# A change to a kernel

A Trainium2 kernel in raw Bass. Each change is traced through the code before it is run; then its result is given, and at the end why.

## The inputs

The reference program's inputs, by name, type and shape:

~~~text
x: float32 [8, 256, 128]
ctx_1024: float32 [8, 64, 128]
mask_BxSxS2_bk0: bool [8, 256, 64]
L0_xattn_ln1_g: float32 [128]
L0_xattn_ln1_b: float32 [128]
L0_xattn_ln2_g: float32 [128]
L0_xattn_ln2_b: float32 [128]
L0_xattn_ln3_g: float32 [128]
L0_xattn_ln3_b: float32 [128]
L0_xattn_a1_wq: float32 [128, 128]
L0_xattn_a1_wk: float32 [128, 128]
L0_xattn_a1_wv: float32 [128, 128]
L0_xattn_a1_wo: float32 [128, 128]
L0_xattn_a1_bo: float32 [128]
L0_xattn_a2_wq: float32 [128, 128]
L0_xattn_a2_wk: float32 [128, 128]
L0_xattn_a2_wv: float32 [128, 128]
L0_xattn_a2_wo: float32 [128, 128]
L0_xattn_a2_bo: float32 [128]
L0_xattn_ff_w1: float32 [128, 1024]
L0_xattn_ff_b1: float32 [1024]
L0_xattn_ff_w2: float32 [512, 128]
L0_xattn_ff_b2: float32 [128]
L0_xattn_d_q1: float32 [1]
L0_xattn_d_k1: float32 [1]
L0_xattn_d_v1: float32 [1]
L0_xattn_d_w1: float32 [1]
L0_xattn_d_q2: float32 [1]
L0_xattn_d_k2: float32 [1]
L0_xattn_d_v2: float32 [1]
L0_xattn_d_w2: float32 [1]
L1_xattn_qn_w: float32 [128]
L1_xattn_qn_b: float32 [128]
L1_xattn_cn_w: float32 [128]
L1_xattn_cn_b: float32 [128]
L1_xattn_n2_w: float32 [128]
L1_xattn_n2_b: float32 [128]
L1_xattn_q_w: float32 [128, 128]
L1_xattn_kv_w: float32 [128, 256]
L1_xattn_proj_w: float32 [128, 128]
L1_xattn_proj_b: float32 [128]
L1_xattn_fc1_w: float32 [128, 512]
L1_xattn_fc1_b: float32 [512]
L1_xattn_fc2_w: float32 [512, 128]
L1_xattn_fc2_b: float32 [128]
L2_xattn_W_qkv: float32 [384, 128]
L2_xattn_b_qkv: float32 [384]
L2_xattn_W_o: float32 [128, 128]
L2_xattn_b_o: float32 [128]
L2_xattn_ln_gamma: float32 [128]
L2_xattn_ln_beta: float32 [128]
L3_xattn_sa_wq: float32 [128, 128]
L3_xattn_sa_bq: float32 [128]
L3_xattn_sa_wk: float32 [128, 128]
L3_xattn_sa_bk: float32 [128]
L3_xattn_sa_wv: float32 [128, 128]
L3_xattn_sa_bv: float32 [128]
L3_xattn_sa_wo: float32 [128, 128]
L3_xattn_sa_bo: float32 [128]
L3_xattn_ca_wq: float32 [128, 128]
L3_xattn_ca_bq: float32 [128]
L3_xattn_ca_wk: float32 [128, 128]
L3_xattn_ca_bk: float32 [128]
L3_xattn_ca_wv: float32 [128, 128]
L3_xattn_ca_bv: float32 [128]
L3_xattn_ca_wo: float32 [128, 128]
L3_xattn_ca_bo: float32 [128]
L3_xattn_ln1_g: float32 [128]
L3_xattn_ln1_b: float32 [128]
L3_xattn_ln2_g: float32 [128]
L3_xattn_ln2_b: float32 [128]
L3_xattn_ln3_g: float32 [128]
L3_xattn_ln3_b: float32 [128]
L3_xattn_router_w: float32 [128, 8]
L3_xattn_router_b: float32 [8]
L3_xattn_e_w1: float32 [8, 128, 512]
L3_xattn_e_b1: float32 [8, 512]
L3_xattn_e_w2: float32 [8, 512, 128]
L3_xattn_e_b2: float32 [8, 128]
~~~

## The kernel

This version passes the check below. Parts that the changes do not touch are left out, as marked.

~~~python
from collections import Counter
from contextlib import ExitStack
import numpy as np
import concourse.bass as bass
from concourse import mybir
F32 = mybir.dt.float32
BF16 = mybir.dt.bfloat16
F16 = mybir.dt.float16
U8 = mybir.dt.uint8
I8 = mybir.dt.int8
ALU = mybir.AluOpType
ACT = mybir.ActivationFunctionType
AX = mybir.AxisListType
P = 128
NBATCH = 8
SEQ = 256
CTX = 64
D = 128
H = 16
DH = D // H
QUADS = 4
# ... lines 22 to 24 left out
SCALE = float(DH) ** -0.5
# ... lines 26 to 31 left out
NCHUNK = NBATCH * SEQ // CHUNK
class Attention:
    def __init__(self, name, over_self, causal=False, masked=False, norm="pre", bias=True):
        self.name, self.over_self, self.causal, self.masked = name, over_self, causal, masked
        self.norm, self.bias = norm, bias
        self.keys = SEQ if over_self else CTX
        self.last = 4
        self.lo, self.hi = 1, 3
        self.shape()
        self.units = NBATCH * self.per_batch
        self.steps = 2 * self.per_batch
        self.table, n, m, s = {}, 0, 0, 0
        for p in range(self.first, self.last + 1):
            for t in range(self.steps):
                for j, items in enumerate(self.rounds[t % self.per_batch]):
                    kinds = [kind[0] for kind, _ in items if 0 <= self.batch(p, t, kind[0]) < NBATCH]
                    if kinds:
                        self.table[p, t, j] = (n, m, s)
                        n, m = n + 1, m + sum(self.parts[kind] for kind in kinds)
                        s += bool(set(kinds) & set("QK")) and not self.quant
# ... lines 52 to 56 left out
    def batch(self, p, t, kind):
        return 2 * p + (t - self.delay.get(kind, 0)) // self.per_batch + self.ahead[kind]
# ... lines 59 to 63 left out
    def round(self, p, t, j):
        if t < 0:
            p, t = p - 1, t + self.steps
        if j >= len(self.rounds[t % self.per_batch]):
            return None
        if isinstance(p, int):
            at = self.table.get((p, t, j))
            return at and (self.ordinal(at[0]), *at[1:], at[0] % 2)
        at = self.table[self.lo, t, j]
        return (*(a + g * (p - self.lo) for a, g in zip(at, self.growth)), at[0] % 2)
    def rounds_before(self, p, t):
        if t < 0:
            p, t = p - 1, t + self.steps
        if isinstance(p, int):
            return 1 + self.ordinal(max((at[0] for key, at in self.table.items() if key < (p, t, 0)), default=-1))
        t = next(x for x in range(t, self.steps) if self.rounds[x % self.per_batch])
        return self.round(p, t, 0)[0]
# ... lines 81 to 106 left out
class QuantAttention(Attention):
    quant = True
    lag = 4
    ahead = {"Q": 1, "K": 1, "V": 1, "T": 2, "N": 2, "C": 1, "G": -1, "O": -1, "M": 0}
    parts = {"Q": 1, "K": 1, "V": 1, "T": 0, "G": 0}
    def shape(self):
        self.heads = UNIT // self.keys
        self.per_batch = 2 * H // self.heads
        if self.over_self:
# ... lines 116 to 121 stand in the diff
        if not self.over_self:
            self.delay["V"] = 1
        self.norm_step = 4 if self.over_self else 0
        self.norm_end = 5 if self.over_self else 0
        self.first = -1 if self.over_self else -2
class FloatAttention(Attention):
    quant = False
    heads = QUADS
    per_batch = QUADS
    ahead = {"Q": 1, "K": 1, "V": 1, "T": 2, "N": 2, "C": 1, "G": -2, "O": -1, "D": -2, "M": 0}
    delay = {}
    parts = {"Q": 0, "K": 1, "V": 0, "T": 0, "G": 0}
    def shape(self):
        q, q2 = (("Q0", 0), ("Q1", 256)), (("Q2", 0), ("Q3", 256))
        k, k2 = (("K0", 0), ("K1", 256)), (("K2", 0), ("K3", 256))
        v, g, turn = (("V", 0),), (("G", 0),), (("T", 0),)
# ... lines 138 to 174 left out
STEPS = ["q1", "k1", "v1", "w1", "q2", "k2", "v2", "w2"]
def counts(layer):
    if isinstance(layer, FeedForward):
        n = NCHUNK * layer.tiles
        c = dict(bn=NBATCH, stats=NBATCH, eps_added=NBATCH, rstd=NBATCH, z=NBATCH, x_based=NBATCH,
                 chunk_turned=NCHUNK, chunk_hT=NCHUNK, up=n, act=n, down=n if layer.experts > 1 else NCHUNK,
                 taken=NCHUNK * layer.experts)
        if layer.norm == "post":
            c["x_scaled"] = NBATCH
        if layer.gated:
            c["gated"] = n
        if layer.experts > 1:
            c.update(hT_part=2 * NCHUNK, u_hi=n // 4, split=n, chain=NCHUNK * layer.chain, routed=NCHUNK * 3, route_exp=NCHUNK * 2, logits=NCHUNK * 3)
        return c
    n = layer.units
    c = dict(round_done=layer.total[0], round_free=layer.total[0], part=layer.total[1], hi_part=layer.total[2],
             bn=NBATCH, stats=NBATCH, eps_added=NBATCH, rstd=NBATCH, z=NBATCH, x_based=NBATCH, context_out=NBATCH)
    if layer.norm == "post":
        c["x_scaled"] = NBATCH
    if layer.norm == "none":
        for name in ("bn", "stats", "eps_added"):
            del c[name]
    if layer.quant:
        c.update(scored=n, maxed=n, exped=n, raw_sum=n // 2, summed=n // 2, normed=n, turned=n, landed=n, valued=n,
# ... lines 199 to 205 stand in the diff
             exped=banks, valued=NBATCH * layer.value_steps, den_ready=NBATCH, context_ready=NBATCH)
    if layer.over_self:
        c["keyed"] = 4 * NBATCH
    else:
        c.update(staged=NBATCH, staged_v=NBATCH, ctx_done=6, ctx_hi=4, ctx_part=4, ctx_keyed=4, ctx_free=6)
        if layer.masked:
            c["staged_m"] = NBATCH
    return c
TOTAL, BASE = Counter(), []
for _layer in LAYERS:
    BASE.append(Counter(TOTAL))
    for _name, _count in counts(_layer).items():
# ... lines 218 to 228 left out
def live(index, count=NBATCH):
    return not isinstance(index, int) or 0 <= index < count
def wait(eng, sem, value):
    if not isinstance(value, int) or value > 0:
        eng.wait_ge(sem, value)
def wait_apart(eng, sem, value, order):
    eng.wait_ge(sem, value)
    if not isinstance(value, int):
        eng.sem_inc(order, 1)
def build(nc, ins, out):
    with ExitStack() as ctx:
        def sb(name, shape, dtype=F32):
            return ctx.enter_context(nc.sbuf_tensor("sb_" + name, shape, dtype))
        def bank(name, cols=512):
            return ctx.enter_context(nc.psum_tensor("ps_" + name, [P, cols], F32))
        X = sb("X", [P, NBATCH, 2, D])
# ... lines 245 to 251 left out
        inv_steps = sb("inv_steps", [P, len(STEPS)])
# ... lines 253 to 267 left out
        ctxT = sb("ctxT", [P, NBATCH, 2, CTX])
        ctx_rows = sb("ctx_rows", [P, 4, D])
        ctxN = sb("ctxN", [P, NBATCH, 2, CTX])
        mask_u8 = sb("mask_u8", [P, NBATCH, 2, CTX], U8)
        mask_b = sb("mask_b", [P, NBATCH, 2, CTX], BF16)
        maskT_u8 = sb("maskT_u8", [P, NBATCH, SEQ], U8)
        maskT_b = sb("maskT_b", [P, NBATCH, SEQ], BF16)
# ... lines 275 to 294 left out
        mask_in = sb("mask_in", [P, 2, 2, CTX], BF16)
        maskT_in = sb("maskT_in", [P, 2, SEQ], BF16)
        hi_part = sb("hi_part", [P, 2, 512], F16)
        QS = sb("QS", [P, 2, QUADS, SEQ], F16)
        KS = sb("KS", [P, 2, 512], F16)
        q8 = sb("q8", [P, 2, 512], I8)
# ... lines 301 to 308 left out
        VC16 = sb("VC16", [P, 2, H // 2, 32], F16)
# ... lines 310 to 337 left out
        SC = [bank("scores0", UNIT), bank("scores1", UNIT)]
        TP = [bank("turned0"), bank("turned1")]
        CO = bank("context")
        RD = bank("rounds")
        S = {n: ctx.enter_context(nc.semaphore("s_" + n)) for n in SEMAPHORES}
        loaded = {n: ctx.enter_context(nc.semaphore("s_load_" + n)) for n in LOAD_ORDER}
        dve_order = ctx.enter_context(nc.semaphore("s_dve_order"))
        pool_order = ctx.enter_context(nc.semaphore("s_pool_order"))
# ... lines 346 to 363 left out
        RDS = {True: [RD, RD], False: [RD, TP[1]]}
# ... lines 365 to 374 left out
        LOADS = {
# ... lines 376 to 380 left out
            "x_rest": [(X[:, 2:NBATCH, :, :], x_in[:, 2:NBATCH])],
# ... lines 382 to 395 left out
        N_LOADS = {k: 16 * len(v) for k, v in LOADS.items()}
# ... lines 397 to 399 left out
        def _(sp):
# ... lines 401 to 404 left out
            with sp.Fori(0, NBATCH // 2) as i:
# ... lines 406 to 409 left out
            sp.wait_ge(fin["stored"], 16 * NBATCH)
        @block.tensor
        def _(pe):
            def quant_scores(L, B, p, t):
                n, u, b = L.steps * p + t, t % L.per_batch, t // L.per_batch % 2
                if not live(n, L.units):
                    return
                wait(pe, S["exped"], B["exped"] + n - 1)
# ... lines 418 to 423 stand in the diff
                    group = slice(32 * (u % 4), 32 * (u % 4) + 32)
                    for h in (0, 512):
                        last = pe.matmul(dst[:, h:h + 512], QS[group, b, 0, tile:tile + P], KBD[group, b, h:h + 512],
                                         start=True, stop=True)
                else:
                    for g in range(2):
                        group = slice(64 * g, 64 * g + 64)
                        last = pe.matmul(dst[:, 512 * g:512 * g + 512], QS[group, b, 0, tile:tile + P],
                                         KBD[group, b, 0:8 * CTX], start=True, stop=True)
                last.then_inc(S["scored"], 1)
            def quant_turn(L, B, p, t):
                t -= L.lag
                n, ring = L.steps * p + t, t % 4
                if not live(n, L.units):
                    return
                made = "normed" if L.over_self else "rounded"
# ... lines 440 to 443 left out
                    last = pe.transpose(dst[:, P * k:P * k + P], E16[:, ring, P * k:P * k + P], ident16[:, :])
                last.then_inc(S["turned"], 1)
            def quant_values(L, B, p, t):
                t -= L.lag + 1
                n, u, b = L.steps * p + t, t % L.per_batch, t // L.per_batch % 2
                if not live(n, L.units):
                    return
# ... lines 451 to 456 stand in the diff
                        c = 256 * g + P * j
                        value = V16[:, b, j, 4 * g + u % 4, :] if L.over_self else VC16[:, b, 2 * g + j, :]
                        last = pe.matmul(CO[32 * g:32 * g + 32, at:at + P], value, src[:, c:c + P],
                                         start=(j == 0 and (u % 4 == 0 or not L.over_self)),
                                         stop=(j == 1 and (u % 4 == 3 or not L.over_self)), skip_group_check=True)
                last.then_inc(S["valued"], 1)
            def query_scores(L, B, p, t, k):
                n, u, b = L.steps * p + t, t % QUADS, t // QUADS % 2
                if not live(n, L.units):
                    return
                if u % 2 == 0 and k == 0:
                    wait(pe, S["round_free"], B["round_free"] + L.rounds_before(p, t - 2))
                if L.over_self and u % 2 == 0 and k == 0:
                    wait(pe, S["keyed"], B["keyed"] + 4 * L.batch(p, t, "M") + u + 2)
                if not L.over_self and u == 0 and k == 0:
                    wait(pe, S["staged"], B["staged"] + L.batch(p, t, "M") + 1)
                    if L.masked:
                        wait(pe, S["staged_m"], B["staged_m"] + L.batch(p, t, "M") + 1)
# ... lines 475 to 477 left out
                if not L.over_self:
                    for i in range(2):
                        last = pe.matmul(dst[:, 256 * i:256 * i + 256], QS[:, b, u, P * i:P * i + P],
                                         K_IN[:, b, 256 * u:256 * u + 256], start=(i == 0), stop=not L.masked,
                                         skip_group_check=True)
                    if L.masked:
                        last = pe.matmul(dst.rearrange("p (i g k) -> p i g k", i=2, g=4), ident_b[:, :],
                                         mask_in[:, b, :, None, :].to_broadcast([P, 2, 4, CTX]), start=False,
                                         stop=True, skip_group_check=True)
                else:
                    keys = KBD[:, b, UNIT * u:UNIT * u + UNIT].rearrange("p (g k) -> p g k", g=4)
                    i, heads, kn = (0, slice(0, 4), P) if k == 0 else (1, slice(2 * k - 2, 2 * k), SEQ)
                    view = dst.rearrange("p (g k) -> p g k", k=kn)
                    pe.matmul(view, QS[:, b, u, P * i:P * i + P], keys[:, heads, 0:kn], start=True, stop=False,
# ... lines 492 to 496 left out
            def turn_max(L, B, p, t):
                n, ring = L.steps * p + t - 1, (t - 1) % 2
                if not live(n, L.units):
# ... lines 500 to 508 left out
            def key_scores(L, B, p, t, k):
                n, u, b, ring = L.steps * p + t - 2, (t - 2) % QUADS, (t - 2) // QUADS % 2, (t - 2) % 2
                if not live(n, L.units):
# ... lines 512 to 514 left out
                q, less = QS[:, b, u, :], max_in[:, ring, :]
# ... lines 516 to 544 left out
            def values(L, B, p, t, kt):
                def products(value, ones, src, at, width, start, stop):
                    for g in range(4):
                        pe.matmul(CO[32 * g:32 * g + 32, at:at + width], value(g), src(g), start=start, stop=stop,
                                  skip_group_check=True)
                    for g in range(4):
                        last = pe.matmul(CO[32 * g:32 * g + 32, SEQ + at:SEQ + at + width], ones, src(g), start=False,
                                         stop=stop, skip_group_check=True)
                    return last
                if L.over_self:
# ... lines 555 to 559 left out
                    if u == 0 and kt == 0:
                        wait(pe, S["context_out"], B["context_out"] + L.batch(p, t - 3, "M"))
# ... lines 562 to 568 left out
                    last.then_inc(S["valued"], 1)
# ... lines 570 to 580 left out
                last.then_inc(S["valued"], 1)
# ... lines 582 to 592 left out
            def round_of(L, B, p, t, j):
                at = L.round(p, t, j)
# ... lines 595 to 598 left out
                wait(pe, S["round_free"], B["round_free"] + at[0] - (0 if L.quant or after_hT else 1))
                bank = RDS[L.quant][at[3]]
                items = [x for x in L.rounds[t % L.per_batch][j] if live(L.batch(p, t, x[0][0]))]
# ... lines 602 to 713 left out
            def experts(L, B):
# ... lines 715 to 718 left out
                def up(c, k):
                    n, e, at = L.tiles * c + k, k // 4, P * (k % 4)
# ... lines 721 to 728 left out
                def down(c, k):
# ... lines 730 to 733 left out
                    at = D * (k % 4)
# ... lines 735 to 801 left out
        def _(act):
            def hi(L, B, p, t, j):
                at = L.round(p, t, j)
                if at is None:
                    return
                items = [x for x in L.rounds[t % L.per_batch][j] if x[0][0] in "QK" and live(L.batch(p, t, x[0][0]))]
                if not items:
                    return
                r, _, _, h = at
                src = RDS[False][h]
                act.wait_ge(S["round_done"], B["round_done"] + r + 1)
                for kind, c in items:
                    which, quad, layer = "QK".index(kind[0]), int(kind[1]), STACKED.index(L.name)
# ... lines 815 to 819 left out
            def quant_exps(L, B, p, t):
                n, ring = L.steps * p + t, t % 4
                if not live(n, L.units):
# ... lines 823 to 825 left out
                used = "normed" if L.over_self else "rounded"
                wait(act, S[used], B[used] + n - 3)
                for h in range(L.heads if L.over_self else BIASED):
                    head = slice(L.keys * h, L.keys * h + L.keys)
# ... lines 830 to 832 left out
                if not L.over_self:
                    act.wait_ge(S["subbed"], B["subbed"] + n + 1)
                    rest = E[:, ring, CTX * BIASED:]
                    last = act.activation(rest, rest, ACT.Exp, scale=scale)
                last.then_inc(S["exped"], 1)
            def land_max(L, B, p, t):
                n, ring = L.steps * p + t - 1, (t - 1) % 2
                if not live(n, L.units):
# ... lines 841 to 843 left out
                act.activation(max_in[:, ring, :], TP[0][:, :].bitcast(BF16)[:, 0:SEQ], ACT.Copy)\
                   .then_inc(S["max_landed"], 1)
            def exps(L, B, p, t, banks):
                n, u, b = L.steps * p + t - 2, (t - 2) % QUADS, (t - 2) // QUADS % 2
                if not live(n, L.units):
                    return
                for k in banks:
                    act.wait_ge(S["scored_t"], B["scored_t"] + L.banks * n + k + 1)
                    if L.over_self:
                        dst = PT[:, (t - 2) % 2, 512 * k:512 * k + 512]
                        if k == 0:
                            wait(act, S["valued"], B["valued"] + n - 1)
                    else:
                        dst = PT[:, b, 512 * u:512 * u + 512]
                        if u == 0:
                            wait(act, S["valued"], B["valued"] + 2 * (L.batch(p, t - 2, "M") - 1))
                    act.activation(dst, SK[(L.banks * (t - 2) + k) % 2], ACT.Exp).then_inc(S["exped"], 1)
            def take_raw_context(L, B, p, t):
                batch, b = L.batch(p, t, "O"), L.batch(0, t, "O") % 2
                if t % QUADS != L.take_step or not live(batch):
                    return
                act.wait_ge(S["valued"], B["valued"] + L.value_steps * (batch + 1))
                act.activation(raw_context[:, b, :], CO[:, :], ACT.Copy).then_inc(S["context_out"], 1)
            def stage(L, B, p, t):
                batch, b = L.batch(p, t, "C"), L.batch(0, t, "C") % 2
                if t % QUADS == 2 and live(batch) and L.masked:
                    wait(act, S["scored_t"], B["scored_t"] + QUADS * (batch - 1))
                    act.activation(mask_in[:, b, :, :], mask_b[:, batch, :, :], ACT.Copy)
                    act.activation(maskT_in[:, b, :], maskT_b[:, batch, :], ACT.Copy).then_inc(S["staged_m"], 1)
                batch, b = L.batch(p, t, "M"), L.batch(0, t, "M") % 2
                if t % QUADS == 0 and live(batch):
                    wait(act, S["valued"], B["valued"] + 2 * (batch - 1))
                    if isinstance(batch, int) and batch == 0:
                        act.wait_ge(S["ctx_free"], B["ctx_free"] + 6)
                    act.activation(VC32[:, b, :, :], VCTX[:, batch, :, :], ACT.Copy).then_inc(S["staged_v"], 1)
# ... lines 879 to 886 left out
            def round_off(L, B, p, t):
                n, ring = L.steps * p + t - 2, (t - 2) % 4
                if not live(n, L.units) or L.over_self or not L.quant:
# ... lines 890 to 892 left out
                act.activation(E16[:, ring, :], E[:, ring, :], ACT.Copy, bias=HALF).then_inc(S["rounded"], 1)
            def quant_take_context(L, B, p, t):
                if (t - L.lag - 1) % L.per_batch:
                    return
                batch, b = L.batch(p, t, "O"), L.batch(0, t, "O") % 2
                if not live(batch):
                    return
# ... lines 900 to 910 stand in the diff
                    return
                def float_body(p):
                    for t in range(L.steps):
                        if L.over_self:
                            take_raw_context(L, B, p, t)
                            exps(L, B, p, t, [0])
                            hi(L, B, p, t - 1, 1)
# ... lines 918 to 930 left out
                wait(act, S["round_free"], B["round_free"])
                wait(act, S["turned"], B["turned"])
                wait(act, S["rounded"], B["rounded"])
# ... lines 934 to 949 left out
            def experts(L, B):
                banks = (*SQ, *SK)
                for s in ("scored_t", "valued"):
# ... lines 953 to 976 left out
        def _(dve):
# ... lines 978 to 1001 left out
            def quant_maxima(L, B, p, t):
                n, ring = L.steps * p + t, t % 4
                if not live(n, L.units):
# ... lines 1005 to 1012 left out
                if not L.over_self:
                    wait(dve, S["rounded"], B["rounded"] + n - 3)
                    dve.tensor_tensor(E[:, ring, CTX * BIASED:].rearrange("p (h k) -> p h k", k=CTX), src[:, BIASED:, :],
                                      neg_raw[:, ring, BIASED:, None].to_broadcast([P, H - BIASED, CTX]),
                                      ALU.subtract).then_inc(S["subbed"], 1)
            def maxima(L, B, p, t, banks):
                n, ring = L.steps * p + t, t % 2
                if not live(n, L.units):
# ... lines 1021 to 1023 left out
                for k in banks:
                    dve.wait_ge(S["scored"], B["scored"] + L.banks * n + k + 1)
                    src = SQ[(L.banks * t + k) % 2]
                    if not L.over_self:
                        dst, src = neg_quad[:, ring, :, :].rearrange("p i g -> p (i g)"), \
                            src.rearrange("p (h k) -> p h k", k=CTX)
                    elif k == 0:
# ... lines 1031 to 1034 left out
            def invert_sums(L, B, p, t):
                n, pair, ring = L.steps * p + t - 2, L.steps // 2 * p + (t - 2) // 2, slice((t - 2) % 4, (t - 2) % 4 + 2)
                if t % 2 or not live(n, L.units):
# ... lines 1038 to 1040 left out
                if not L.over_self:
                    dve.tensor_reduce(row_sum[:, ring, BIASED:], E[:, ring, CTX * BIASED:].rearrange(
                        "p r (h k) -> p r h k", k=CTX), AX.X, ALU.add).then_inc(S["row_summed"], 1)
                    dve.wait_ge(S["row_summed"], B["row_summed"] + pair + 1)
# ... lines 1045 to 1049 left out
            def take_context(L, B, p, t):
                batch, b = L.batch(p, t, "D"), L.batch(0, t, "D") % 2
                if t % QUADS or not live(batch):
# ... lines 1053 to 1058 left out
            def quant_land(L, B, p, t):
                t -= L.lag
                n, ring = L.steps * p + t, t % 2
                if not live(n, L.units):
                    return
                wait(dve, S["valued"], B["valued"] + n - 1)
# ... lines 1065 to 1067 left out
            def round_of(L, B, p, t, j):
                at = L.round(p, t, j)
                if at is None:
                    return
                r, m, s, h = at
                bank = RDS[L.quant][h]
                items = [x for x in L.rounds[t % L.per_batch][j] if live(L.batch(p, t, x[0][0]))]
                done = [0]
                def part(ins):
                    done[0] += 1
                    ins.then_inc(S["part"], 1)
                    dve.wait_ge(S["part"], B["part"] + m + done[0])
                dve.wait_ge(S["round_done"], B["round_done"] + r + 1)
                if not L.quant and any(kind[0] in "QK" for kind, _ in items):
                    dve.wait_ge(S["hi_part"], B["hi_part"] + s + 1)
                if L.quant and items[0][0] == "Q0":
                    int_items(L, B, bank, items, p, t, h, m).then_inc(S["round_free"], 1)
                    return
                for kind, c in items:
                    b, batch = L.batch(0, t, kind[0]) % 2, L.batch(p, t, kind[0])
                    if kind == "T":
                        dst, src = hT[:, b, :], bank[:, c:c + SEQ]
                        if L.norm == "none":
                            last = dve.tensor_copy(dst, src)
                        else:
                            last = dve.tensor_scalar(dst, src, col(L.name + "_g"), col(L.name + "_b"), ALU.mult, ALU.add)
                    elif kind == "G":
                        dve.wait_ge(S["x_based"], B["x_based"] + batch + 1)
# ... lines 1096 to 1114 stand in the diff
                which, quad, layer = "QK".index(kind[0]), int(kind[1]), STACKED.index(L.name)
                dst = KS[:, h, c:c + SEQ] if which else QS[:, b, quad, :]
                if which:
                    wait(dve, S["keyed"], B["keyed"] + 2 * (2 * batch + quad // 2))
                if not L.bias:
                    last = dve.tensor_tensor(dst, bank[:, c:c + SEQ], hi_part[:, h, c:c + SEQ], ALU.subtract)
                else:
                    last = dve.scalar_tensor_tensor(dst, bank[:, c:c + SEQ], stack_bias[:, layer, which, quad:quad + 1],
# ... lines 1123 to 1125 left out
                part(last)
                for g in range(2):
                    slot = SEQ * (4 * quad + g)
                    last = dve.tensor_scalar(KBD[:, b, slot:slot + SEQ], dst, in_quad[:, g:g + 1], None, ALU.mult)
                return last
            def value_item(L, bank, c0, b, h, part):
                n = SEQ if L.over_self else P
# ... lines 1133 to 1139 stand in the diff
                    dst = bass.AP(V16.tensor, V16[:, b, 0, 0, 0].offset, [V16.ap[0], [4 * 32, 8], [32 + DH, 4], [1, DH]])
                    return dve.tensor_copy(dst, src.rearrange("p (x i c) -> p x i c", i=4, c=DH))
                if L.over_self:
                    dst = V32[:, b, :, :, :].rearrange("p t (g i) c -> p t g i c", g=4)
                    src = src.rearrange("p (t g c) -> p t g c", t=2, g=4)
                    for t in range(2):
                        for i in range(4):
# ... lines 1147 to 1159 stand in the diff
                    wait(dve, S["scored_t"], B["scored_t"] + QUADS * (batch - 1))
                    if isinstance(batch, int) and batch == 0:
                        dve.wait_ge(S["ctx_keyed"], B["ctx_keyed"] + 4)
                        dve.wait_ge(S["ctx_free"], B["ctx_free"] + 4)
                    dve.tensor_copy(K_IN[:, b, :], KCTX[:, batch, :]).then_inc(S["staged"], 1)
            def context_keys(L, B):
                layer = STACKED.index(L.name)
                for i, src in enumerate((*SQ, *SK)):
# ... lines 1168 to 1178 left out
                    for g in range(2):
                        block = KCTX[:, :, CTX * (4 * i + g):CTX * (4 * i + g) + CTX]
                        last = dve.tensor_scalar(block, dst.rearrange("p (b k) -> p b k", b=NBATCH), in_quad[:, g:g + 1],
                                                 None, ALU.mult)
                    last.then_inc(S["ctx_free"], 1)
            def context_values(L, B):
                halves = [slice(0, CTX), slice(CTX, 2 * CTX)]
                bias = row(L.name + "_v").rearrange("p (g c) -> p g c", g=4) if L.bias else None
                dve.wait_ge(values_cleared, 1)
                for half, bank in enumerate((TP[0], CO)):
                    dve.wait_ge(S["ctx_done"], B["ctx_done"] + 5 + half)
                    for x in range(4):
                        dst = VCTX[:, 4 * half + x, :, :].rearrange("p (g j) c -> p g j c", g=4)
                        src = bank[:, P * x:P * x + P].rearrange("p (g c) -> p g c", g=4)
                        for i in range(4):
                            rows_, c = halves[i % 2], slice(DH * i, DH * i + DH)
                            if L.bias:
                                last = dve.tensor_tensor(dst[rows_, :, i // 2, c], src[rows_, :, c], bias[rows_, :, c],
                                                         ALU.add)
                            else:
                                last = dve.tensor_copy(dst[rows_, :, i // 2, c], src[rows_, :, c])
                    last.then_inc(S["ctx_free"], 1)
            def quant_step(L, p, t):
                i, o = LAYERS.index(L), t % L.per_batch
                B, batch, b = BASE[i], L.batch(p, t, "N"), L.batch(0, t, "N") % 2
                normed = live(batch) if L.name == "a1" else live(batch - 2, NBATCH - 2)
                NB = B
                if isinstance(batch, int) and NBATCH <= batch < NBATCH + 2:
                    normed, NB, batch = True, BASE[i + 1], batch - NBATCH
# ... lines 1208 to 1214 left out
                for j in range(len(L.rounds[t % L.per_batch])):
# ... lines 1216 to 1219 left out
            def attention(L, B, after):
                if L.quant:
                    L.run_quant(dve, quant_step)
                    return
                wait(dve, S["round_free"], B["round_free"])
                wait(dve, S["taken"], B["taken"])
                if not L.over_self:
                    for s in ("scored_t", "staged", "staged_v", "valued"):
                        wait(dve, S[s], B[s])
                def head(p, t):
                    if isinstance(p, int) and p == L.last and t == 0:
                        dve.wait_ge(S["round_free"], B["round_free"] + L.rounds_before(p, -2))
                        head_norms(*after)
                def float_body(p):
                    for t in range(L.steps):
                        batch, b = L.batch(p, t, "N"), L.batch(0, t, "N") % 2
                        norm = t % QUADS == L.norm_step and live(batch) and not (isinstance(batch, int) and batch < 2)
# ... lines 1237 to 1261 left out
            def feed_forward(L, B, after):
                wait(dve, S["round_free"], B["round_free"])
# ... lines 1264 to 1468 left out
            def setup_float(part):
                link, n = float_link, float_links
                if part == 0:
# ... lines 1472 to 1480 left out
                    for u in range(QUADS):
                        last = dve.memset(quad_ones[:, u, DH * u:DH * u + DH], 1.0)
                    link(last)
                    link(dve.memset(pair_ones[:, :, :], 0.0))
                    for i in range(4):
                        last = dve.memset(pair_ones[CTX * (i % 2):CTX * (i % 2) + CTX, i // 2, DH * i:DH * i + DH],
                                          1.0)
                    link(last)
                if part == 1:
# ... lines 1490 to 1495 left out
                if part == 2:
                    link(dve.tensor_copy(head_sel[:, :, :], max_rows[:, :, None].to_broadcast([P, QUADS, P])))
                    link(dve.tensor_copy(pair_sel[:, :, :].rearrange("p a (b k) -> p (a b) k", b=2),
                                         max_rows[:, :, None].to_broadcast([P, QUADS, CTX])))
# ... lines 1500 to 1508 left out
                if part == 3:
                    dve.wait_ge(setup_t, 1)
                    for i in range(2):
                        last = dve.tensor_scalar(ctxN[:, :, i, :], CO[:, :].rearrange("p (b k) -> p b k", b=NBATCH),
# ... lines 1513 to 1530 left out
        def _(pool):
            def inverse_std(B, batch, b, stats="stats", eps="eps_added", sems=S):
                wait_apart(pool, sems[stats], B[stats] + batch + 1, pool_order)
# ... lines 1534 to 1536 left out
            def base(L, B, batch, b):
                wait_apart(pool, S["z"], B["z"] + batch + 1, pool_order)
                x = X[:, batch, :, :]
                if L.norm == "post":
                    pool.tensor_tensor(x, z[:, b, :, :], row(L.name + "_g")[:, None, :].to_broadcast([P, 2, D]),
                                       ALU.mult).then_inc(S["x_scaled"], 1)
                    wait_apart(pool, S["x_scaled"], B["x_scaled"] + batch + 1, pool_order)
# ... lines 1544 to 1548 left out
            def split_max(L, B, p, t):
                n, ring = L.steps * p + t, t % 2
                if not live(n, L.units):
                    return
                wait_apart(pool, S["maxed"], B["maxed"] + L.banks * (n + 1), pool_order)
                if live(n - 2, L.units):
                    wait_apart(pool, S["max_turned"], B["max_turned"] + n - 1, pool_order)
                hi, lo = max_parts[:, ring, :, 0:QUADS], max_parts[:, ring, :, QUADS:2 * QUADS]
                pool.tensor_copy(hi, neg_quad[:, ring, :, :]).then_inc(S["max_hi"], 1)
                wait_apart(pool, S["max_hi"], B["max_hi"] + n + 1, pool_order)
                pool.tensor_tensor(lo, neg_quad[:, ring, :, :], hi, ALU.subtract).then_inc(S["max_split"], 1)
            def normalise(L, B, p, t):
                n, pair, ring = L.steps * p + t - 2, L.steps // 2 * p + (t - 2) // 2, (t - 2) % 4
                if not live(n, L.units):
                    return
                wait_apart(pool, S["summed"], B["summed"] + pair + 1, pool_order)
                if L.over_self:
                    if live(n - 4, L.units):
                        wait_apart(pool, S["turned"], B["turned"] + n - 3, pool_order)
# ... lines 1568 to 1570 left out
                else:
                    e = E[:, ring, :].rearrange("p (h k) -> p h k", h=H)
                    last = pool.tensor_tensor(e, e, inv_sum[:, ring, :, None].to_broadcast([P, H, CTX]), ALU.mult)
                last.then_inc(S["normed"], 1)
            def keys(L, B, p, t):
                if t % L.per_batch:
                    return
                batch, b = L.batch(p, t, "K"), L.batch(0, t, "K") % 2
# ... lines 1579 to 1585 stand in the diff
                                              slots[:, j:j + 1], 0.0, ALU.mult, ALU.add)
                last.then_inc(S["keyed"], 1)
            def context_keys(L, B):
                for i in range(QUADS):
                    pool.wait_ge(S["ctx_part"], B["ctx_part"] + i + 1)
                    for g in range(2, 4):
                        block = KCTX[:, :, CTX * (4 * i + g):CTX * (4 * i + g) + CTX]
                        last = pool.tensor_scalar(block, KS[:, i % 2, :].rearrange("p (b k) -> p b k", b=NBATCH),
                                                  in_quad[:, g:g + 1], 0.0, ALU.mult, ALU.add)
                    last.then_inc(S["ctx_keyed"], 1)
            def quad_keys(L, B, p, t):
# ... lines 1597 to 1599 left out
                at = L.round(p, t, j)
                if at is None or not live(L.batch(p, t, "K")):
                    return
                b = L.batch(0, t, "K") % 2
                for i, (kind, c) in enumerate(L.rounds[t % L.per_batch][j]):
                    wait_apart(pool, S["part"], B["part"] + at[1] + i + 1, pool_order)
                    for g in range(2, 4):
                        slot = SEQ * (4 * int(kind[1]) + g)
                        last = pool.tensor_scalar(KBD[:, b, slot:slot + SEQ], KS[:, at[3], c:c + SEQ],
# ... lines 1609 to 1618 left out
            def quant_step(L, p, t):
                i, o = LAYERS.index(L), t % L.per_batch
                B, batch, b = BASE[i], L.batch(p, t, "N"), L.batch(0, t, "N") % 2
                normed = live(batch) if L.name == "a1" else live(batch - 2, NBATCH - 2)
                NL, NB = L, B
                if isinstance(batch, int) and NBATCH <= batch < NBATCH + 2:
                    normed, NL, NB, batch = True, LAYERS[i + 1], BASE[i + 1], batch - NBATCH
# ... lines 1626 to 1631 left out
            def attention(L, B, after):
                if L.quant:
                    L.run_quant(pool, quant_step)
                    return
                def body(p):
                    for t in range(L.steps):
                        if isinstance(p, int) and p == L.last and t == 0:
                            head_norms(*after)
                        o = t % L.per_batch
                        batch, b = L.batch(p, t, "N"), L.batch(0, t, "N") % 2
                        headed = isinstance(batch, int) and batch < 2
                        if o == L.norm_step and live(batch) and not headed:
# ... lines 1644 to 1653 left out
                        if o == L.norm_end and live(batch) and not headed:
                            base(L, B, batch, b)
                L.run(pool, body)
            def setup_float():
# ... lines 1658 to 1670 left out
                pool.wait_ge(S["valued"], BASE[2]["valued"])
# ... lines 1672 to 1696 left out
            def split_weights(i):
# ... lines 1698 to 1700 left out
                parts, scaled = (up_parts, down_parts)[i % 2][:, i // 2, :], act_g[:, i % 2, :]
# ... lines 1702 to 1704 left out
                pool.tensor_scalar(parts[:, 0:FF], scaled, 1.0, 0.0, ALU.mult, ALU.add).then_inc(weights_split, 1)
                pool.wait_ge(weights_split, 3 * i + 2)
                pool.tensor_tensor(parts[:, FF:2 * FF], scaled, parts[:, 0:FF], ALU.subtract).then_inc(weights_split, 1)
            def experts(L, B):
                pool.sem_inc(fin["scaled"], 2)
                def route_exp(c, src, dst, at):
                    pool.wait_ge(S["chain"], B["chain"] + L.chain * c + at)
# ... lines 1712 to 1736 left out
def kernel(**inputs):
# ... lines 1738 to 1740 left out
    def stack(weight, over_self):
        if over_self:
            parts = weight.reshape(-1, 4, QUADS, DH).transpose(0, 2, 1, 3).reshape(-1, QUADS, 32)
        else:
            parts = weight.reshape(-1, QUADS, 32)
# ... lines 1746 to 1751 left out
    square.update(x1_v=kv[:, D:], x1_o=a[L1 + "proj_w"], x2_v=qkv[2 * D:].T, x2_o=a[L2 + "W_o"].T,
                  sa_v=a[L3 + "sa_wv"], sa_o=a[L3 + "sa_wo"], ca_v=a[L3 + "ca_wv"], ca_o=a[L3 + "ca_wo"])
# ... lines 1754 to 1799 left out
    for name, value in data.items():
        value = np.ascontiguousarray(value)
        arrays["in_" + name] = value
        ins[name] = nc.dram_tensor("in_" + name, value.shape, mybir.dt.from_np(value.dtype), kind="ExternalInput").ap()
# ... lines 1804 to 1806 left out
~~~

## The check

Each version is built for the chip and then run in the instruction-level simulator with its race detector on. The run must end, and the outputs must be finite and agree with the reference within bounds. A version can fail by a data race, a semaphore race, a deadlock, NaN or inf, wrong values, a read of memory that it has not written, or a refusal by the build. The simulator fills memory that was never written with NaN and refuses most reads of bytes that still belong to an earlier tile.

## Change 1, to the kernel above

~~~diff
--- before.py
+++ after.py
@@ -116,6 +116,7 @@
             self.rounds = [[(("Q0", 0), ("K0", 256))], [], [], [], [], [(("V", 0),)], [(("G", 0),)], [(("T", 0),)]]
         else:
             self.last, self.lo, self.hi = 5, 2, 3
+            self.parts = {"Q": 0, "K": 1, "V": 0, "T": 0, "G": 0}
             self.ahead = dict(self.ahead, V=0)
             self.rounds = [[(("Q0", 0), ("K0", 256)), (("V", 0),)], [(("G", 0), ("T", 256))]]
         self.delay = {"O": self.lag + 1, "G": self.lag + (2 if self.over_self else 1)}
@@ -199,7 +200,7 @@
                  keyed=NBATCH)
         c["raw_max"] = n
         if not layer.over_self:
-            c.update(subbed=n, row_summed=n // 2, rounded=n)
+            c.update(subbed=n, row_summed=n // 2, rounded=n, q_cast=NBATCH, v_cast=NBATCH)
         return c
     banks = n * layer.banks
     c.update(scored=banks, maxed=banks, max_hi=n, max_split=n, max_turned=n, max_landed=n, scored_t=banks,
@@ -418,6 +419,8 @@
                 if u == 0:
                     wait(pe, S["round_free"], B["round_free"] + L.rounds_before(p, t))
                     wait(pe, S["keyed"], B["keyed"] + L.batch(p, t, "M") + 1)
+                    if not L.over_self:
+                        wait(pe, S["q_cast"], B["q_cast"] + L.batch(p, t, "M") + 1)
                 tile = P * (u // 4 if L.over_self else u)
                 dst = SC[t % 2]
                 if L.over_self:
@@ -451,6 +454,8 @@
                 wait(pe, S["landed"], B["landed"] + n + 1)
                 if u == 0:
                     wait(pe, S["context_out"], B["context_out"] + L.batch(p, t, "M"))
+                    if not L.over_self:
+                        wait(pe, S["v_cast"], B["v_cast"] + L.batch(p, t, "M") + 1)
                 src, at = PT16[:, t % 2, :], P * (u // 4 if L.over_self else u)
                 for j in range(2):
                     for g in range(4):
@@ -900,11 +905,31 @@
                 act.wait_ge(S["valued"], B["valued"] + L.per_batch * (batch + 1))
                 scale = out_scale[:, 0:1] if L.name == "a1" else out_scale[:, 1:2]
                 act.activation(context[:, b, :], CO[:, 0:SEQ], ACT.Copy, scale=scale).then_inc(S["context_out"], 1)
+            def cross_casts(L, B, p, t):
+                at = L.round(p, t, 0)
+                batch, b = L.batch(p, t, "Q"), L.batch(0, t, "Q") % 2
+                if live(batch):
+                    act.wait_ge(S["round_free"], B["round_free"] + at[0] + 1)
+                    act.activation(QS[:, b, 0, :], q8[:, at[3], 0:SEQ], ACT.Copy).then_inc(S["q_cast"], 1)
+                at = L.round(p, t, 1)
+                batch, b = L.batch(p, t, "V"), L.batch(0, t, "V") % 2
+                if live(batch):
+                    act.wait_ge(S["round_free"], B["round_free"] + at[0] + 1)
+                    wait(act, S["valued"], B["valued"] + L.per_batch * (batch - 1))
+                    src = q8[:, at[3], 0:P].rearrange("p (g m a c) -> p g m a c", g=4, m=2, a=2)
+                    for i in range(2):
+                        rows_ = slice(CTX * i, CTX * i + CTX)
+                        half = VC16[rows_, b, 0, DH * i:DH * i + DH]
+                        dst = bass.AP(half.tensor, half.offset, [half.ap[0], [64, 4], [48, 2], [1, DH]])
+                        last = act.activation(dst, src[rows_, :, :, i, :], ACT.Copy)
+                    last.then_inc(S["v_cast"], 1)
             def quant_step(L, p, t):
                 B = BASE[LAYERS.index(L)]
                 quant_take_context(L, B, p, t)
                 quant_exps(L, B, p, t)
                 round_off(L, B, p, t)
+                if not L.over_self and t % L.per_batch == 0:
+                    cross_casts(L, B, p, t)
             def attention(L, B):
                 if L.quant:
                     L.run_quant(act, quant_step)
@@ -1096,19 +1121,27 @@
                         x = X[:, batch, :, :]
                         last = dve.tensor_tensor(x, bank[:, c:c + SEQ].rearrange("p (t d) -> p t d", t=2), x, ALU.add)
                     elif kind == "V":
-                        wait(dve, S["valued"], B["valued"] + L.per_batch * (batch - 1))
+                        if L.quant and not L.over_self:
+                            wait(dve, S["q_cast"], B["q_cast"] + batch + 1)
+                        else:
+                            wait(dve, S["valued"], B["valued"] + L.per_batch * (batch - 1))
                         last = value_item(L, bank, c, b, h, part)
                     else:
                         last = stack_item(L, B, bank, kind, batch, c, b, h, part)
                 last.then_inc(S["round_free"], 1)
             def int_items(L, B, bank, items, p, t, h, m):
-                for kind, c in items:
+                for kind, c in items if L.over_self else items[::-1]:
                     i = STEPS.index(kind[0].lower() + L.name[1])
                     nk = SEQ if kind == "Q0" or L.over_self else CTX
                     if kind == "K0":
                         wait(dve, S["keyed"], B["keyed"] + L.batch(p, t, "K"))
-                    dve.tensor_scalar(q8[:, h, c:c + nk], bank[:, c:c + nk], inv_steps[:, i:i + 1], None, ALU.mult)\
-                       .then_inc(S["part"], 1)
+                    elif not L.over_self:
+                        wait(dve, S["v_cast"], B["v_cast"] + L.batch(p, t, "Q") - 1)
+                    last = dve.tensor_scalar(q8[:, h, c:c + nk], bank[:, c:c + nk], inv_steps[:, i:i + 1], None, ALU.mult)
+                    if kind == "K0" or L.over_self:
+                        last.then_inc(S["part"], 1)
+                if not L.over_self:
+                    return last
                 dve.wait_ge(S["part"], B["part"] + m + 1)
                 return dve.tensor_copy(QS[:, L.batch(0, t, "Q") % 2, 0, :], q8[:, h, 0:SEQ])
             def stack_item(L, B, bank, kind, batch, c, b, h, part):
@@ -1133,7 +1166,10 @@
                 src = bank[:, c0:c0 + n]
                 if L.quant:
                     i = STEPS.index("v" + L.name[1])
-                    part(dve.tensor_scalar(q8[:, h, c0:c0 + n], src, inv_steps[:, i:i + 1], None, ALU.mult))
+                    last = dve.tensor_scalar(q8[:, h, c0:c0 + n], src, inv_steps[:, i:i + 1], None, ALU.mult)
+                    if not L.over_self:
+                        return last
+                    part(last)
                     src = q8[:, h, c0:c0 + n]
                 bias = row(L.name + "_v").rearrange("p (g c) -> p g c", g=4) if L.bias else None
                 if L.over_self and L.quant:
@@ -1147,13 +1183,6 @@
                             c = slice(DH * i, DH * i + DH)
                             last = dve.tensor_tensor(dst[:, t, :, i, c], src[:, t, :, c], bias[:, :, c], ALU.add)
                     return last
-                src = src.rearrange("p (g m a c) -> p g m a c", g=4, m=2, a=2)
-                for i in range(2):
-                    rows_ = slice(CTX * i, CTX * i + CTX)
-                    half = VC16[rows_, b, 0, DH * i:DH * i + DH]
-                    dst = bass.AP(half.tensor, half.offset, [half.ap[0], [64, 4], [48, 2], [1, DH]])
-                    last = dve.tensor_copy(dst, src[rows_, :, :, i, :])
-                return last
             def stage_keys(L, B, p, t):
                 batch, b = L.batch(p, t, "C"), L.batch(0, t, "C") % 2
                 if t % QUADS == 2 and live(batch):
@@ -1579,7 +1608,7 @@
                 if not live(batch):
                     return
                 at, nk = L.round(p, t, 0), L.keys
-                wait_apart(pool, S["part"], B["part"] + at[1] + 2, pool_order)
+                wait_apart(pool, S["part"], B["part"] + at[1] + (2 if L.over_self else 1), pool_order)
                 slots = in_quad if L.over_self else in_half
                 for j in range(slots.shape[-1]):
                     last = pool.tensor_scalar(KBD[:, b, nk * j:nk * j + nk], q8[:, at[3], SEQ:SEQ + nk],
~~~

### Trace

1. The diff, in order.
 - `shape`: for the quantised cross layer, `parts` becomes K 1 and Q, V 0.
 - `counts`: adds `q_cast` and `v_cast`, NBATCH each.
 - `quant_scores` (PE): at u == 0 waits on `q_cast` before reading QS.
 - `quant_values` (PE): at u == 0 waits on `v_cast` before reading VC16.
 - ACT: new `cross_casts`, q8 to QS and q8 to VC16, called last in `quant_step` on even t.
 - DVE `round_of`, kind V: the `valued` wait becomes `q_cast >= batch + 1` for this layer.
 - DVE `int_items`: order becomes K0 then Q0, with a `v_cast >= batch - 1` wait before Q0. The QS copy goes, and `part` is incremented by K0 only.
 - DVE `value_item`: returns the q8 write, and the VC16 copies are removed.
 - Pool `keys`: waits for `part + 1` instead of `+ 2`.

2. Geometry. `self.heads = UNIT // self.keys`. The score matmuls write `512 * g` for two g, so UNIT is 1024 and heads is 1024 // 64 = 16. Then `per_batch` = 2 * 16 // 16 = 2 and `steps` = 4. `rounds[0]` holds the Q0/K0 round at j = 0 and the V round at j = 1, and `rounds[1]` holds G/T.

3. Batches per step, from `2 * p + (t - delay) // per_batch + ahead`.
 - Q and K: no delay, ahead 1. p=0: t=0 gives 1, t=2 gives 2.
 - V: ahead 0, and `self.delay["V"] = 1` stands unchanged. p=0: t=0 gives (0-1)//2 = -1, t=2 gives (2-1)//2 = 0.
 - T: ahead 2. p=-1: t=1 gives 0, t=3 gives 1. p=0: t=1 gives 2, t=3 gives 3.
 - G: delay lag + 1 = 5, ahead -1. p=1: t=3 gives 2 - 1 - 1 = 0, its first live batch.
 So V for batch q-2 shares a step with Q for batch q.

4. Table numbering n, live rounds only: T0 is 0, Q0/K0 is 1 (p=-1, t=2), T1 is 2, Q1/K1 is 3 (p=0, t=0, where V is -1 and absent), T2 is 4, Q2/K2 is 5 (p=0, t=2, j=0), V0 is 6 (same step, j=1), T3 is 7, Q3/K3 is 8, V1 is 9, T4 is 10, Q4/K4 is 11, V2 is 12. `ordinal` is left out. The slot is `at[0] % 2` of the raw number.

5. Does the `part` count match? K0 increments once per batch, and the table adds parts Q 0 + K 1, with V 0. Batch q's Pool wait is at[1] + 1, which is q + 1, and K0 is issued first and carries the increment. `shape()` runs before the table is formed, so the instance dict is in force. That closes with the line `self.parts = {"Q": 0, "K": 1, ...}`.

6. Are the ACT operands legal? q8 is I8 in SBUF, and QS and VC16 are F16 in SBUF. The VC16 access pattern takes its partitions from `half.ap[0]`, and its steps of 64 and 48 are those of the removed DVE copy. The source view keeps shape [64, 4, 2, 8] and the destination is [64, 4, 2, 8]. Each range starts at partition 0 or 64. Nothing objectionable here.

7. Is overwriting QS and VC16 ordered? For VC16, ACT waits `valued >= 2 * (batch - 1)`, so both units of batch-2 are valued. For QS there is no explicit wait on `scored` for batch-2. However, `quant_exps` on the same queue at step t waits on the scores of its unit in the left-out lines, presumably. At p=0, t=2 the cast is of batch 2 and unit 2 belongs to batch 1, so batch 0's scores (units 0 and 1) come earlier. The deciding `scored` wait is in left-out lines, and nothing is concluded from it.

8. Is the new DVE wait before Q0 reachable? The line is `wait(dve, S["v_cast"], B["v_cast"] + L.batch(p, t, "Q") - 1)`.
 - Q0: B - 1. Before any cast B is 0, so `value > 0` fails and nothing is emitted.
 - Q1: B + 0, met.
 - Q2, at p=0, t=2, round 5: B + 1. One V cast of this layer must have finished.
 The only increment of `v_cast` is on ACT in `cross_casts`, after V0. V0 is live first at p=0, t=2, since p=0, t=0 gives -1.

9. Can ACT make the V0 cast while DVE waits in round 5? ACT at p=0, t=2 first takes the Q part of `cross_casts`, with batch 2: `act.wait_ge(S["round_free"], B["round_free"] + at[0] + 1)`, the freeing of round 5. Round 5's `round_free` increment is attached to the Q0 `tensor_scalar` that `int_items` returns, and that instruction sits behind the `v_cast` wait. So ACT stops before it reaches V. Even without that wait, the V part needs `round_free` for round 6.

10. Could round 6 be produced ahead of round 5 by some order hidden in lines 1216 to 1219? PE in `round_of` waits `S["round_free"], B["round_free"] + at[0] - (0 if L.quant or after_hT else 1)`. For a quantised layer that is at[0] with nothing subtracted, so V0's matmuls start only after every earlier round is freed, because RDS[True] is `[RD, RD]`, a single bank. Round 6 therefore depends on round 5's release, whatever order DVE takes j in. The cycle is: DVE Q2 waits for the V0 cast, the V0 cast waits for the release of rounds 5 and 6, and the release of round 5 waits for DVE Q2.

11. Might another release or an earlier base satisfy the count? `TOTAL` and `BASE` are cumulative and `v_cast` is added only for quantised cross layers, NBATCH each. Its base equals all earlier increments exactly, so no surplus increment exists to meet B + 1. Might the V delay have been meant as zero? With V at q-1, the `batch - 1` threshold would be the preceding cast and reachable, but `self.delay["V"] = 1` makes the companion V equal to q-2, whose cast comes after Q.

12. The V wait, briefly. `q_cast >= batch + 1` at V1 (n=9, slot 1) asks for Q1's cast, yet slot 1 columns 0:256 last held Q2 (n=5), which needs q_cast 3. That is one too low. ACT reads q8 for Q2 only after round 5 is freed, so unless another wait implies that cast this could be a race. Likewise Q1 (n=3, slot 1) overwrites Q0's q8 columns (n=1, slot 1) with only a `v_cast >= B + 0` wait. Whether `quant_maxima` on DVE sits behind a `scored` wait that implies `q_cast` 1 is decided partly by left-out order. PE unit 0 is at p=0, t=0, the same step as Q1, so ordering here depends on where round_of falls in the step.

13. Weighing. The circular wait of steps 8 to 10 is certain on every schedule and arises at Q batch 2 of the quantised cross layer. The unordered q8 overwrite at Q1 comes earlier in program order and might be reported first, but it hangs on left-out lines. The V1 race of step 12, if it is one, lies beyond the hang. The expectation is that DVE, ACT and PE stop on one another in the first steps of that layer.

Verdict before the run: it deadlocks (chance of passing: 4 in 100).

### Result

The version deadlocked.

~~~text
DeadlockException: Deadlock detected!
simulate(): machine quiescent with 23 timeline(s) still parked — deadlock:
  core 0 I-10973: parked on SemWait { wait: SyncWait { sync_type: semaphore, id: 126, ant_name: Some("s_v_cast"), wait_mode: sem_ge_imm, wait_value: Some(1), wait_reg: None }, receive_overhead_ns: 7 }
  core 0 I-1373: parked on SemWait { wait: SyncWait { sync_type: semaphore, id: 101, ant_name: Some("s_round_free"), wait_mode: sem_ge_imm, wait_value: Some(37), wait_reg: None }, receive_overhead_ns: 29 }
  core 0 I-15310: parked on SemWait { wait: SyncWait { sync_type: semaphore, id: 108, ant_name: Some("s_z"), wait_mode: sem_ge_imm, wait_value: Some(12), wait_reg: None }, receive_overhead_ns: 35 }
[cut]
~~~

## Trying a fix

Steps 8 to 10 found this: I-10973, parked on `s_v_cast` at 1, is the wait before Q of batch 2. `L.batch(p, t, "Q") - 1` is one too high. The repair must count only casts of earlier steps and order every q8 reuse, step 12's included. The message is cut.

~~~diff
--- before.py
+++ after.py
@@ -1123,5 +1123,5 @@
                     elif kind == "V":
                         if L.quant and not L.over_self:
-                            wait(dve, S["q_cast"], B["q_cast"] + batch + 1)
+                            wait(dve, S["v_cast"], B["v_cast"] + batch)
                         else:
                             wait(dve, S["valued"], B["valued"] + L.per_batch * (batch - 1))
@@ -1137,5 +1137,6 @@
                         wait(dve, S["keyed"], B["keyed"] + L.batch(p, t, "K"))
                     elif not L.over_self:
-                        wait(dve, S["v_cast"], B["v_cast"] + L.batch(p, t, "Q") - 1)
+                        wait(dve, S["q_cast"], B["q_cast"] + L.batch(p, t, "Q"))
+                        wait(dve, S["v_cast"], B["v_cast"] + L.batch(p, t, "Q") - 2)
                     last = dve.tensor_scalar(q8[:, h, c:c + nk], bank[:, c:c + nk], inv_steps[:, i:i + 1], None, ALU.mult)
                     if kind == "K0" or L.over_self:
~~~

Q of batch q waits for casts Q q-1 and V q-3. V of batch v waits for cast V v-1, which ACT issues after Q v+1. All belong to an earlier even step, so the cycle opens. This covers Q0 to Q2 and V5 to V7, which share slot 1, and asks for no ninth cast. Left-out ordering around QS, VC16 and layer changes remains a moderate risk. Chance of passing: 83 in 100.

The patched version passed the check.

The passing run confirms that the cycle is gone. No run tested a hunk alone, and the patched version was not run on a chip. The patch cures the fault and keeps the casts on ACT. It orders slightly more than the slots need: from Q3 on the `q_cast` wait adds nothing to the `v_cast` wait, and V1 to V5 also wait for a V cast from the other slot.

## Why change 1 failed

An engine must not wait for a count that can be reached only through a release that the engine itself makes after that wait. The rule comes from the code and the message. Before the change DVE both wrote and copied the Q and V columns of q8, and the `part` waits ordered each copy after its write. A chip would hang too: the Trainium skill's page on debugging hangs names unsatisfiable semaphore waits as a cause.

The trace in hindsight. The forecast was right, and steps 8 to 10 decided it. Recounted: Q2 is raw number 5, V0 is 6, V1 is 9 and Q4 is 11.

Step 12's first fault, V1 waiting for `q_cast` 2 where Q2's cast needs 3, is one too low by the slots. The patched version waits for V0's cast instead, which ACT issues after Q2's. Whether the lower count would race was not run.

Step 12's other doubt, Q1 over Q0 in slot 1, gets an explicit wait in the patched version: Q1 waits for Q0's cast. The failing run reported a deadlock and no race, and the likely cover is PE's `q_cast` wait in `quant_scores`, whose place before Q1's write rests on left-out lines. Steps 7 and 12 rested on left-out lines too. The `round_free` value 37 cannot be assigned, because `ordinal` is left out.

To carry over. When a buffer's copy moves to another engine and the writer gains a wait on that copy, compute which batch of each kind is live in the first step where the wait is emitted. Check that the awaited cast does not itself need this write's release.
